# A change to a kernel

A Trainium2 kernel in Tile for eight cores. Each change is traced through the code before it is run; then its result is given, and at the end why.

## The inputs

From the reference program:

~~~python
kernel_name = 'mk_decoder_preln_d1_seqx_r4_683c66'
~~~

The reference program's inputs, by name, type and shape, before any split over the cores:

~~~text
x: bfloat16 [32, 128, 256]
ctx_1024: bfloat16 [32, 128, 256]
L0_attn_Wq: bfloat16 [256, 256]
L0_attn_bq: bfloat16 [256]
L0_attn_Wk: bfloat16 [256, 256]
L0_attn_bk: bfloat16 [256]
L0_attn_Wv: bfloat16 [256, 256]
L0_attn_bv: bfloat16 [256]
L0_attn_Wo: bfloat16 [256, 256]
L0_attn_bo: bfloat16 [256]
L0_xattn_Wq: bfloat16 [256, 256]
L0_xattn_Wk: bfloat16 [256, 256]
L0_xattn_Wv: bfloat16 [256, 256]
L0_ffn_w1_w: bfloat16 [1024, 256]
L0_ffn_w1_s: bfloat16 [1024]
L0_ffn_w2_w: bfloat16 [1024, 256]
L0_ffn_w2_s: bfloat16 [1024]
L0_ffn_h1_w: bfloat16 [1024, 1024]
L0_ffn_h1_s: bfloat16 [1024]
L0_ffn_h2_w: bfloat16 [1024, 1024]
L0_ffn_h2_s: bfloat16 [1024]
L0_ffn_w3_w: bfloat16 [256, 1024]
L0_ffn_w3_s: bfloat16 [256]
~~~

## The kernel

This version passes the check below. Parts that the changes do not touch are left out, as marked.

~~~python
from contextlib import ExitStack
from concourse import mybir
F32 = mybir.dt.float32
BF16 = mybir.dt.bfloat16
ACT = mybir.ActivationFunctionType
ALU = mybir.AluOpType
AX = mybir.AxisListType
ENG = mybir.EngineType
GROUPS = [list(range(8))]
EIGHT = ("core_a", "core_b", "hbm")
NB = 4
def input_shard_spec():
    rows = (EIGHT, None)
    vec = (EIGHT,)
    return {
# ... lines 16 to 19 left out
        "L0_ffn_h1_w": rows,
        "L0_ffn_h2_w": rows,
        "L0_ffn_w3_w": rows,
        "L0_ffn_w1_s": vec,
        "L0_ffn_w2_s": vec,
        "L0_ffn_h1_s": vec,
# ... lines 26 to 45 stand in the diff
        self.rels, self.slot, self.t = 0, None, None
# ... lines 47 to 138 stand in the diff
                    cost += 108
                rows = o.rows
# ... lines 141 to 172 stand in the diff
        for d in o.deps:
            if d.eng != o.eng:
                t = max(t, d.end + (0 if d.eng == "X" else 350 if d.eng == "WIRE" or o.eng == "WIRE" else 190))
            elif o.eng not in ("PE", "WIRE"):
                t = max(t, d.end + 125)
        return t
def kernel(tc, ins, outs):
# ... lines 180 to 183 left out
    def idle(slot, n):
        t = pp.tile([128, 512], F32, name="idle", tag=f"p{slot}", bufs=1)
        for _ in range(n):
            pe.matmul(t[:, 0:128], lhsT=zeros["w"][:], rhs=zeros["w"][:], start=True, stop=True)
    plan = Plan(idle)
    op = plan.op
    with ExitStack() as stack:
# ... lines 191 to 198 left out
        class Buf:
            def __init__(self, shape, dtype, name, bufs):
                self.args = (shape, dtype, name, bufs)
                self.t = None
            def __getitem__(self, k):
                if self.t is None:
                    shape, dtype, name, bufs = self.args
# ... lines 206 to 213 left out
        bias = single([128, 3, 256], BF16, "bias")
# ... lines 215 to 223 left out
        x_bf = single([128, NB, 256], BF16, "x_bf")
        ctx_bf = single([128, NB, 256], BF16, "ctx_bf")
        wnat, nat, came = {}, {}, {}
# ... lines 227 to 243 left out
        bo = single([128, 256], BF16, "bo")
# ... lines 245 to 251 left out
        bv = single([128, 256], BF16, "bv")
# ... lines 253 to 268 left out
        v1 = [single([128, 16, 17], BF16, f"v1_{b}") for b in range(NB)]
        v2 = [single([128, 16, 17], BF16, f"v2_{b}") for b in range(NB)]
        negm = [single([128, 4, 32], BF16, f"negm{i}") for i in range(2 * NB)]
        def mk_band():
# ... lines 273 to 275 left out
        def mk_par():
            dve.tensor_reduce(out=par[:], in_=band[:].rearrange("p j a d -> p a j d"), axis=AX.XY, op=ALU.add)
            dve.tensor_scalar(out=parq[:], in0=par[:], scalar1=0.25, scalar2=None, op0=ALU.mult)
        def mk_causal():
# ... lines 280 to 282 left out
        def mk_ones():
            for t in v1 + v2:
                pool.memset(t[:, :, 16:17], 1.0)
        def mk_sel(j):
            def f():
                if j == 0:
                    pool.memset(esel[:], 0.0)
                pool.affine_select(out=esel[:], in_=esel[:], compare_op=ALU.not_equal, fill=1.0,
                                   base=-32 * j, pattern=[[-1, 4], [0, 128]], channel_multiplier=1)
            return f
        def mk_negm():
# ... lines 294 to 325 stand in the diff
        h1a = single([128, 8, 8, 128], BF16, "h1_all")
        h2m = single([128, 8, 128], BF16, "h2_mine")
        h2a = single([128, 8, 8, 128], BF16, "h2_all")
        w3m = single([128, 8, 32], BF16, "w3_mine")
        w3a = single([128, 8, 8, 32], BF16, "w3_all")
        y = single([128, NB, 256], BF16, "y")
# ... lines 332 to 339 left out
        link, landed = {}, []
        def open_link():
            link["cc"] = stack.enter_context(
                tc.collective(replica_groups=GROUPS, shared_outs=[d for d, _ in shared], sems=len(shared)))
        def send(i):
            cc = link["cc"]
# ... lines 346 to 353 stand in the diff
                if extra is None:
# ... lines 355 to 366 stand in the diff
                        for kb in range(2):
                            c = (w * 2 + kb) * 128
# ... lines 369 to 392 stand in the diff
            rs = Buf([128, 1], F32, "rs", 4)
            xn = Buf([128, 256], BF16, "xn", 4)
            def stats():
                dve.bn_stats(out=st[:], in_=src)
            def aggr():
                dve.bn_aggr(out=mv[:], in_=st[:])
            def eps():
                dve.tensor_scalar(out=ve[:], in0=mv[:, 1:2], scalar1=1e-5, scalar2=None, op0=ALU.add)
            def rstd():
                pool.tensor_tensor(out=rs[:], in0=ve[:], in1=halfneg[:], op=ALU.pow)
# ... lines 403 to 421 stand in the diff
                          start=(kb == 0), stop=(kb == 1 and bi is None))
            if bi is not None:
                pe.matmul(ps[:, 0:256], lhsT=ones[:], rhs=bias[:, bi, :], start=False, stop=True)
        def chan_major(ps, col, xT, w, bi=None):
            for mb in range(2):
                dst = ps[:, col + mb * 128 : col + mb * 128 + 128]
                for kb in range(2):
                    pe.matmul(dst, lhsT=w(kb, mb), rhs=xT[:, kb, :],
                              start=(kb == 0), stop=(kb == 1 and bi is None))
                if bi is not None:
                    pe.matmul(dst, lhsT=bias[:, bi, mb * 128 : mb * 128 + 128], rhs=ones[:], start=False, stop=True)
        def plain(n):
# ... lines 434 to 441 stand in the diff
                chan_major(bk, 0, cT, plain("xattn_Wk"))
            def even():
                (dve.tensor_scalar_mul if ("kT", b) in ON_DVE else act.mul)(flat(kT[:, b, 0]), bk[:, 0:256], 0.25)
            def odd():
                if ("kT1", b) in ON_DVE:
                    dve.tensor_scalar(out=flat(kT[:, b, 1]), in0=bk[:, 0:256], scalar1=parq[:, 1:2], scalar2=None, op0=ALU.mult)
                else:
                    act.mul(out=flat(kT[:, b, 1]), in_=bk[:, 0:256], mul=parq[:, 1:2])
# ... lines 450 to 463 stand in the diff
                    if first:
                        psum(o)
                    for blk in range(2):
                        for pr in range(2):
                            h, c = blk * 8 + j * 2 + pr, (blk * 2 + pr) * 128
                            pe.matmul(o[:, h * 17 : h * 17 + 17], lhsT=pts[j][:, c : c + 128],
                                      rhs=v[:, h, :], start=True, stop=True)
# ... lines 471 to 484 stand in the diff
            qm = Buf([128, 2, 128], BF16, "qm", 3)
            def mqk():
                psum(q)
                chan_major(q, 0, xT, plain("attn_Wq"), 0)
                chan_major(q, 256, xT, plain("attn_Wk"), 1)
            def mv():
                psum(sv)
                tok_major(sv, xT, "attn_Wv", 2 if V_BIAS[b] == "e" else None)
            def vadd(eng, src):
                return lambda: eng.tensor_tensor(out=v1[b][:, :, 0:16], in0=heads(src()), in1=heads(bv[:]), op=ALU.add)
            def phi():
                dve.scalar_tensor_tensor(out=flat(qk[:]), in0=e[:], scalar=1.0, in1=q[:], op0=ALU.min, op1=ALU.max)
            def odd():
                if b in ODD_ACT:
# ... lines 499 to 520 stand in the diff
                    for p in range(2):
                        for j in range(4):
                            if blk == 0 and p == 0:
                                psum(sb[j])
                            g = slice(32 * j, 32 * j + (32 if p else 16))
                            c = (blk * 2 + p) * 128
# ... lines 527 to 537 stand in the diff
                return lambda: act.copy(out=flat(pts[j][:]), in_=sb[j][:])
            def on_sbuf(j):
                return lambda: dve.tensor_tensor(out=flat(pts[j][:]), in0=flat(pts[j][:]), in1=flat(causal[:]), op=ALU.mult)
            def on_pool(j):
                return lambda: pool.affine_select(out=pts[j][:], in_=pts[j][:], compare_op=ALU.is_ge, fill=0.0,
                                                  base=0, pattern=[[0, 4], [1, 128]], channel_multiplier=-1)
            done = {}
            for how in "pds":
                for j in range(4):
# ... lines 547 to 559 stand in the diff
                def __init__(self, p):
# ... lines 561 to 568 stand in the diff
            def floor():
                dve.tensor_scalar(out=den[:], in0=hv(o)[:, :, 16:17], scalar1=1e-6, scalar2=None, op0=ALU.add)
            def inv():
                dve.reciprocal(out=rec[:], in_=den[:])
# ... lines 573 to 605 stand in the diff
                    for p in range(2):
                        for j in range(4):
                            if blk == 0 and p == 0:
                                psum(sb[j])
                            g = slice(32 * j, 32 * j + (32 if p else 16))
# ... lines 611 to 623 stand in the diff
                    return lambda: dve.tensor_reduce(out=nm[:, j, 0:4], in_=sb[j][:].rearrange("p (s k) -> p s k", s=4),
                                                     axis=AX.X, op=ALU.max, negate=True)
                tb = Bank("mm", BF16)
                nmT = Buf([128, 128], BF16, "nmT", 3)
                def mt():
                    psum(tb)
                    pe.transpose(tb[:, 0:128], flat(nm[:]), ident[:])
                def scores():
# ... lines 632 to 638 left out
                def shift():
                    for s in range(4):
                        for j in js:
                            g = slice(32 * j, 32 * j + 32)
                            pe.matmul(ab[j][:, s * 128 : s * 128 + 128], lhsT=esel[g, s, :], rhs=nmT[g, :],
# ... lines 644 to 660 stand in the diff
                dve.reciprocal(out=rec[:], in_=hv(o)[:, :, 16:17])
            def norm():
                dve.tensor_tensor(out=heads(ao[:]), in0=hv(o)[:, :, 0:16],
                                  in1=rec[:].broadcast_to([128, 16, 16]), op=ALU.mult)
# ... lines 665 to 675 stand in the diff
            hB = single([128, 8, 128], BF16, f"hB{b}")
# ... lines 677 to 683 stand in the diff
                    psum(ps)
                    for i in range(2):
                        for w in range(2):
                            c = (w * 2 + i) * 128
                            for kb in range(2):
                                pe.matmul(ps[:, c : c + 128], lhsT=fa[:, m0 + i, w, kb, :], rhs=x3T[:, b, kb, :],
                                          start=(kb == 0), stop=(kb == 1))
                def half():
                    dve.scalar_tensor_tensor(out=flat(t[:]), in0=flat(g[:]), scalar=1.0, in1=ps[:, 0:256],
                                             op0=ALU.add, op1=ALU.mult)
                def gate():
                    dve.tensor_tensor(out=flat(hA[:, m0 : m0 + 2, :]), in0=ps[:, 256:512], in1=flat(t[:]), op=ALU.mult)
                def up():
# ... lines 697 to 711 stand in the diff
                    def mm(k0, ps=ps, m0=m0):
                        def fn():
                            if k0 == 0:
                                psum(ps)
                            for i in range(4):
                                for kb in (k0, k0 + 1):
                                    pe.matmul(ps[:, i * 128 : i * 128 + 128], lhsT=wa[:, m0 + i, kb, :], rhs=src[:, kb, :],
                                              start=(kb == 0 and i == 0), stop=(kb == 7 and i == 3))
                        return fn
                    def gelu(ps=ps, m0=m0):
# ... lines 722 to 734 stand in the diff
                    def fn():
                        if k0 == 0:
                            psum(ps)
                        for kb in range(k0, k1):
                            pe.matmul(ps[:, 0 : c1 - c0], lhsT=hC[:, kb, :], rhs=w3a[:, c0 // 32 : c1 // 32, kb, :],
                                      start=(kb == 0), stop=(kb == 7))
                    return fn
                def add(ps=ps, c0=c0, c1=c1):
                    dve.tensor_tensor(out=y[:, b, c0:c1], in0=ps[:, 0 : c1 - c0], in1=x2[:, b, c0:c1], op=ALU.add)
                def give(i=i, c0=c0, c1=c1):
                    send(4 + b + i)
# ... lines 746 to 756 stand in the diff
        prep("attn_Wo", "Wo")
        prep("xattn_Wk", "xWk")
        prep("xattn_Wv", "xWv")
        prep("xattn_Wq", "xWq")
# ... lines 761 to 763 left out
        for b in range(NB):
            kr, vr = ctx_side(b)
            x3.append(attn2(b, attn1(b), kr, vr))
# ... lines 767 to 771 stand in the diff
~~~

## The check

Each version is built for the chip and then run in the instruction-level simulator with its race detector on. The run must end, and the outputs must be finite and agree with the reference within bounds. A version can fail by a data race, a semaphore race, a deadlock, NaN or inf, wrong values, a read of memory that it has not written, or a refusal by the build. The simulator fills memory that was never written with NaN and refuses most reads of bytes that still belong to an earlier tile. Tile gives a tile its slot at its first write; tiles of one tag take their slots in the order in which the code first writes them, while other ready work may be reordered; a deadlock over slots is found when the kernel is built.

## Change 1, to the kernel above

~~~diff
--- before.py
+++ after.py
@@ -26,20 +26,42 @@
         "L0_ffn_h2_s": vec,
         "L0_ffn_w3_s": vec,
     }
-STAGGER = 12000
-SWITCH, ROWS = 3000, 0
-ORDER = {}
-for _n in ("ln1", "qk", "v1", "s1", "mask1", "pv1", "o1", "ln2", "q2", "l2", "max2", "st2", "exp2", "pv2", "ln3",
-           "ctxk", "ctxv", "silu", "h1", "h2", "w3", "fw"):
-    ORDER.update({(_n, _b): 0 for _b in range(NB)})
-ORDER.update({_n: 0 for _n in ("Wq", "Wk", "Wv", "Wo", "xWk", "xWv", "xWq")})
-ON_DVE = {"Wq"}
-MASKS = ["ddps"] * NB
-X2_POOL = set()
-GATE_POOL = set()
-V_BIAS = ["e"] * NB
+ON_DVE = {
+    ("aT", 3), ("cT", 0), ("cT", 2), ("kT", 3), ("nmT", 0), ("nmT", 1), ("nmT", 2), ("nmT", 3), ("q2", 0),
+    ("q2", 3), ("x3T", 1), ("xT1", 3), ("xT2", 1), ("xT2", 3), "Wk", "Wo",
+}
+MASKS = ["dspp", "dppp", "dppp", "dppp"]
+X2_POOL = {2}
+GATE_POOL = {(0, 0), (0, 2), (0, 4), (0, 6), (1, 0), (1, 2), (1, 4), (1, 6)}
+V_BIAS = ["e", "e", "e", "p"]
 ODD_ACT = set()
-HALVES = set()
+HALVES = {0}
+SEQUENCE = [
+    0, 9, 1, 2, 3, 52, 10, 53, 54, 134, 14, 55, 11, 135, 12, 136, 15, 56, 137, 13, 57, 138, 58, 212, 139, 59, 213,
+    140, 214, 290, 215, 205, 291, 145, 60, 206, 4, 216, 141, 146, 292, 61, 63, 142, 62, 127, 5, 217, 24, 65, 25, 64,
+    143, 66, 83, 128, 18, 67, 16, 71, 45, 69, 68, 17, 72, 144, 70, 74, 46, 218, 75, 147, 73, 19, 7, 148, 30, 76, 77,
+    149, 219, 293, 78, 79, 153, 150, 80, 22, 151, 155, 47, 81, 152, 40, 82, 48, 35, 84, 154, 49, 220, 85, 156, 165,
+    157, 158, 159, 86, 20, 23, 160, 243, 87, 161, 21, 88, 26, 162, 89, 221, 27, 50, 6, 132, 51, 90, 163, 133, 210,
+    28, 222, 8, 164, 91, 294, 211, 225, 29, 226, 92, 322, 295, 166, 229, 233, 93, 223, 227, 167, 230, 94, 231, 31,
+    228, 168, 224, 95, 169, 32, 232, 96, 170, 36, 296, 98, 171, 301, 37, 297, 97, 33, 34, 105, 99, 101, 298, 38,
+    234, 106, 235, 236, 237, 100, 302, 238, 102, 172, 303, 109, 239, 104, 173, 240, 107, 103, 108, 299, 241, 110,
+    242, 113, 114, 111, 300, 244, 174, 129, 112, 245, 115, 175, 130, 246, 116, 304, 176, 117, 305, 247, 41, 118,
+    308, 248, 207, 119, 131, 283, 309, 310, 120, 39, 249, 121, 208, 122, 312, 306, 123, 42, 250, 209, 177, 124, 43,
+    178, 307, 284, 251, 313, 182, 125, 252, 288, 311, 126, 314, 315, 179, 253, 289, 362, 254, 181, 367, 365, 180,
+    363, 316, 372, 368, 364, 370, 185, 369, 375, 366, 183, 373, 317, 377, 318, 184, 371, 319, 186, 44, 374, 380,
+    320, 378, 387, 376, 321, 187, 379, 388, 188, 381, 323, 190, 191, 389, 324, 189, 192, 325, 285, 255, 326, 287,
+    256, 327, 390, 260, 328, 382, 391, 258, 383, 259, 384, 257, 385, 286, 193, 261, 386, 194, 263, 262, 195, 264,
+    196, 397, 266, 197, 392, 198, 393, 199, 200, 329, 398, 201, 265, 399, 202, 268, 330, 269, 270, 267, 400, 331,
+    203, 271, 401, 272, 394, 204, 273, 274, 395, 275, 407, 412, 396, 276, 332, 413, 277, 402, 278, 415, 414, 279,
+    408, 403, 410, 409, 416, 422, 333, 411, 280, 417, 423, 404, 425, 281, 424, 334, 418, 405, 335, 282, 432, 426,
+    336, 420, 406, 464, 419, 433, 338, 465, 421, 456, 337, 460, 457, 466, 434, 467, 461, 435, 462, 458, 427, 436,
+    463, 428, 459, 339, 429, 430, 340, 452, 431, 341, 342, 453, 343, 442, 454, 347, 455, 443, 473, 468, 346, 469,
+    345, 470, 344, 444, 348, 349, 350, 351, 474, 352, 353, 475, 354, 476, 355, 445, 477, 356, 357, 471, 358, 437,
+    359, 438, 472, 360, 439, 361, 446, 483, 484, 485, 493, 478, 494, 479, 495, 497, 496, 486, 498, 501, 499, 487,
+    505, 500, 502, 440, 503, 506, 480, 504, 441, 507, 481, 508, 447, 482, 448, 488, 449, 489, 450, 514, 451, 490,
+    509, 491, 515, 492, 510, 511, 512, 516, 513, 517, 524, 518, 525, 519, 520, 521, 522, 526, 523, 527, 529, 528,
+    534, 530, 535, 531, 536, 532, 537, 533, 538,
+]
 class Bank:
     def __init__(self, kind, dtype=F32):
         self.kind, self.dtype = kind, dtype
@@ -47,92 +69,46 @@
     def __getitem__(self, k):
         return self.t[k]
 class Op:
-    def __init__(self, eng, cost, fn, deps, prio, acq, rel, table, rows):
-        self.eng, self.cost, self.fn, self.deps, self.prio = eng, cost, fn, deps, prio
+    def __init__(self, eng, cost, fn, deps, acq, rel, table, rows):
+        self.eng, self.cost, self.fn, self.deps = eng, cost, fn, deps
         self.acq, self.rel, self.table, self.rows = acq, rel, table, rows
-        self.end, self.due = None, 0
+        self.end = None
 class Plan:
     KINDS = {"mm": (0, 1, 2, 3), "f": (2, 3, 0, 1), "s": (4, 5, 6, 7)}
     def __init__(self, idle):
         self.ops = []
         self.idle = idle
-    def op(self, eng, cost, fn, deps=(), prio=0, acq=(), rel=(), table=None, rows=False):
-        o = Op(eng, cost, fn, [d for d in deps if d is not None], (prio, len(self.ops)), list(acq), list(rel), table, rows)
+    def op(self, eng, cost, fn, deps=(), acq=(), rel=(), table=None, rows=False):
+        o = Op(eng, cost, fn, [d for d in deps if d is not None], list(acq), list(rel), table, rows)
         for b in o.rel:
             b.rels += 1
         self.ops.append(o)
         return o
     def at(self, t):
-        o = Op("X", 0, None, [], (0, 0), [], [], None, False)
+        o = Op("X", 0, None, [], [], [], None, False)
         o.end = t
         return o
-    def order(self):
+    def order(self, sequence):
         free = {e: 0.0 for e in ("PE", "ACT", "DVE", "POOL", "WIRE")}
         slot_free = [0.0] * 8
         table, rows = "exp", False
         s_left = sum(1 for o in self.ops if any(b.kind == "s" for b in o.acq))
-        f_begun = False
         out = []
-        users = {}
-        for o in reversed(self.ops):
-            o.way = o.cost + 190 + max(getattr(o, "way", 0), o.due)
-            for d in o.deps:
-                d.way = max(getattr(d, "way", 0), o.way)
-        for o in self.ops:
-            o.prio = (o.prio[0] - o.way, o.prio[1])
-            o.missing = 0
-            for d in o.deps:
-                if d.eng != "X":
-                    o.missing += 1
-                    users.setdefault(id(d), []).append(o)
-        ready = [o for o in self.ops if o.missing == 0]
-        for o in ready:
-            o.after = self.after(o)
-        def slots_for(banks):
-            pick, t = [], 0.0
-            for b in banks:
-                allowed = list(self.KINDS[b.kind])
-                if b.kind == "f" and s_left == 0:
-                    allowed += self.KINDS["s"]
-                allowed = [i for i in allowed if i not in pick]
-                if not allowed:
-                    return None, None
-                i = min(allowed, key=lambda i: slot_free[i])
-                if slot_free[i] == float("inf"):
-                    return None, None
-                pick.append(i)
-                t = max(t, slot_free[i])
-            return pick, t
-        while ready:
-            best = {}
-            for o in ready:
-                t = max(free[o.eng], o.after)
-                pick = []
-                if o.acq:
-                    pick, tb = slots_for(o.acq)
-                    if pick is None:
-                        continue
-                    t = max(t, tb + 190)
-                best.setdefault(o.eng, []).append((t, o, pick))
-            choice = None
-            for e, cand in best.items():
-                t0 = min(c[0] for c in cand)
-                now = [c for c in cand if c[0] <= t0 + 60]
-                c = min(now, key=lambda c: self.rank(c[1], table, rows))
-                soon = [h for h in cand if h[1].prio < c[1].prio and t0 + 60 < h[0] < c[0] + c[1].cost - 60 and h[0] < t0 + 350]
-                if soon:
-                    h = min(soon, key=lambda h: self.rank(h[1], table, rows))
-                    c = min((x for x in now if x[0] + x[1].cost <= h[0] + 60), key=lambda x: self.rank(x[1], table, rows), default=h)
-                if choice is None or c[0] < choice[0]:
-                    choice = c
-            t, o, pick = choice
+        for i in sequence:
+            o = self.ops[i]
+            t, pick = max(free[o.eng], self.after(o)), []
+            for b in o.acq:
+                allowed = self.KINDS[b.kind] + (self.KINDS["s"] if b.kind == "f" and s_left == 0 else ())
+                pick.append(min((i for i in allowed if i not in pick), key=lambda i: slot_free[i]))
+                t = max(t, slot_free[pick[-1]] + 190)
+            assert t < float("inf"), "no bank"
             cost = o.cost
             if o.eng == "PE":
                 begun = max(free["PE"], 700)
                 n = int((t - begun - 50) / 107 if t < 5000 else (t - begun - 100) * 0.85 / 66)
                 unused = [i for i in range(8) if i not in pick and slot_free[i] <= begun]
                 if n > 0 and unused:
-                    out.append(Op("PE", 0, lambda n=n, i=unused[0]: self.idle(i, n), [], 0, [], [], None, False))
+                    out.append(lambda n=n, i=unused[0]: self.idle(i, n))
                 if t < 5000:
                     cost *= 1.62
                 if o.rows and not rows:
@@ -141,32 +117,19 @@
             if o.table and o.table != table:
                 cost += 1283
                 table = o.table
-            o.start = t
             o.end = t + cost
             free[o.eng] = o.end
             for b, i in zip(o.acq, pick):
                 b.slot, b.done = i, 0.0
                 slot_free[i] = float("inf")
-                f_begun = f_begun or b.kind == "f"
-            if any(b.kind == "s" for b in o.acq):
-                s_left -= 1
+            s_left -= any(b.kind == "s" for b in o.acq)
             for b in o.rel:
                 b.rels -= 1
                 b.done = max(b.done, o.end)
                 if b.rels == 0:
                     slot_free[b.slot] = b.done
-            ready.remove(o)
-            for u in users.get(id(o), ()):
-                u.missing -= 1
-                if u.missing == 0:
-                    u.after = self.after(u)
-                    ready.append(u)
-            out.append(o)
+            out.append(o.fn)
         return out
-    @staticmethod
-    def rank(o, table, rows):
-        late = SWITCH if o.table and o.table != table else ROWS if o.rows and not rows else 0
-        return o.prio[0] + late, o.prio[1]
     @staticmethod
     def after(o):
         t = 0.0
@@ -294,32 +257,32 @@
             for b in range(NB):
                 for t in negm[2 * b : 2 * b + (2 if b in HALVES else 1)]:
                     pool.memset(t[:], 0.0)
-        c_band = op("POOL", 1057, mk_band, prio=0)
-        c_par = op("DVE", 399, mk_par, [c_band], prio=0)
-        c_causal = op("POOL", 1165, mk_causal, prio=0)
-        c_ones = op("POOL", 568, mk_ones, [c_causal], prio=0)
-        c_sel = [op("POOL", 579 if j else 1165, mk_sel(j), [plan.at(7000)], prio=0) for j in range(4)]
-        c_negm = op("POOL", 540 + 135 * len(HALVES), mk_negm, [plan.at(7000)], prio=0)
+        c_band = op("POOL", 1057, mk_band)
+        c_par = op("DVE", 399, mk_par, [c_band])
+        c_causal = op("POOL", 1165, mk_causal)
+        c_ones = op("POOL", 568, mk_ones, [c_causal])
+        c_sel = [op("POOL", 1165, mk_sel(0), [plan.at(7000)])]
+        c_sel += [op("POOL", 579, mk_sel(j), c_sel[:]) for j in range(1, 4)]
+        c_negm = op("POOL", 540 + 135 * len(HALVES), mk_negm, [plan.at(7000)])
         wT, wready = {}, {}
-        def evac(key, prio, n, dst, src, deps, rel, half=False):
+        def evac(key, n, dst, src, deps, rel, half=False):
             if key in ON_DVE:
                 cost = (n / 1.92 if half else n / 0.96) + 66
-                return op("DVE", cost, lambda: dve.tensor_copy(out=dst(), in_=src()), deps, prio, rel=rel)
-            return op("ACT", n / 1.2 + 51, lambda: act.copy(out=dst(), in_=src()), deps, prio, rel=rel)
+                return op("DVE", cost, lambda: dve.tensor_copy(out=dst(), in_=src()), deps, rel=rel)
+            return op("ACT", n / 1.2 + 51, lambda: act.copy(out=dst(), in_=src()), deps, rel=rel)
         def flat(t):
             return t.rearrange("p a b -> p (a b)")
         def prep(n, key):
             wT[n] = single([128, 2, 256], BF16, n + "T")
             b = Bank("mm", BF16)
-            prio = ORDER[key]
             def mm():
                 psum(b)
                 for kb in range(2):
                     for mb in range(2):
                         c = kb * 256 + mb * 128
                         pe.transpose(b[:, c : c + 128], wnat[n][:, mb, kb * 128 : kb * 128 + 128], ident[:])
-            t = op("PE", 264, mm, [came[n]], prio, acq=[b])
-            wready[n] = evac(key, prio, 512, lambda: flat(wT[n][:]), lambda: b[:, 0:512], [t], [b], True)
+            t = op("PE", 264, mm, [came[n]], acq=[b])
+            wready[n] = evac(key, 512, lambda: flat(wT[n][:]), lambda: b[:, 0:512], [t], [b], True)
         fm = single([128, 2, 2, 128], BF16, "w12_mine")
         fa = single([128, 8, 2, 2, 128], BF16, "w12_all")
         h1m = single([128, 8, 128], BF16, "h1_mine")
@@ -346,8 +309,8 @@
             d, s = shared[i]
             inc = cc.remote_dma_broadcast_einops(d, s, remote_sem=cc.sems[i], repeat="R p f -> S p R f")
             cc.wait_inc(cc.sems[i], inc, acquire=[d])
-        c_link = op("POOL", 200, open_link, prio=0)
-        def scaled(n, prio, extra=None):
+        c_link = op("POOL", 200, open_link)
+        def scaled(n, extra=None):
             t, s = nat[n]
             o = single(list(t.shape), BF16, n + "sc")
             def f():
@@ -355,12 +318,11 @@
                     dve.tensor_scalar(out=o[:], in0=t[:], scalar1=s[:], scalar2=None, op0=ALU.mult)
                 else:
                     dve.tensor_scalar(out=o[:], in0=t[:], scalar1=s[:], scalar2=extra, op0=ALU.mult, op1=ALU.mult)
-            return o, op("DVE", 129 + t.shape[1] * 0.261, f, [came[n]], prio)
+            return o, op("DVE", 129 + t.shape[1] * 0.261, f, [came[n]])
         def ffn_weight(i):
             b = Bank("mm", BF16)
-            prio = ORDER["fw", i]
             if i == 0:
-                srcs = [scaled("w1", prio, 0.5), scaled("w2", prio)]
+                srcs = [scaled("w1", 0.5), scaled("w2")]
                 def mm():
                     psum(b)
                     for w, (o, _) in enumerate(srcs):
@@ -369,24 +331,24 @@
                             pe.transpose(b[:, c : c + 128], o[:, kb * 128 : kb * 128 + 128], ident[:])
                 cols, dst = 512, shared[0][1]
             else:
-                srcs = [scaled(("h1", "h2", "w3")[i - 1], prio)]
+                srcs = [scaled(("h1", "h2", "w3")[i - 1])]
                 p = 32 if i == 3 else 128
                 cols, dst = 8 * p, shared[i][1]
                 def mm():
                     psum(b)
                     for kb in range(8):
                         pe.transpose(b[:, kb * p : kb * p + p], srcs[0][0][:, kb * 128 : kb * 128 + 128], ident[0:p, 0:p])
-            t = op("PE", 260 if i == 0 else 500, mm, [o for _, o in srcs], prio, acq=[b])
-            e = evac(("fw", i), prio, cols, lambda: dst, lambda: b[:, 0:cols], [t], [b], True)
-            g = op("POOL", 100, lambda: send(i), [e, c_link], prio)
-            landed.append(op("WIRE", cols * 5.69, lambda: None, [g], prio))
+            t = op("PE", 260 if i == 0 else 500, mm, [o for _, o in srcs], acq=[b])
+            e = evac(("fw", i), cols, lambda: dst, lambda: b[:, 0:cols], [t], [b], True)
+            g = op("POOL", 100, lambda: send(i), [e, c_link])
+            landed.append(op("WIRE", cols * 5.69, lambda: None, [g]))
         x1 = single([128, NB, 256], F32, "x1")
         x2 = single([128, NB, 256], F32, "x2")
         kT = single([128, NB, 2, 2, 128], BF16, "kT")
         x3T = single([128, NB, 2, 128], BF16, "x3T")
         def heads(t):
             return t.rearrange("p (h d) -> p h d", h=16)
-        def layernorm(src, deps, prio, cost=323):
+        def layernorm(src, deps, cost=323):
             st = Buf([128, 6], F32, "st", 4)
             mv = Buf([128, 2], F32, "mv", 4)
             ve = Buf([128, 1], F32, "ve", 4)
@@ -403,19 +365,19 @@
             def norm():
                 dve.tensor_scalar(out=xn[:], in0=src, scalar1=mv[:, 0:1], scalar2=rs[:],
                                   op0=ALU.subtract, op1=ALU.mult)
-            a = op("DVE", 335, stats, deps, prio)
-            a = op("DVE", 75, aggr, [a], prio)
-            a = op("DVE", 70, eps, [a], prio)
-            r = op("POOL", 505, rstd, [a], prio - 60)
-            return xn, op("DVE", cost, norm, [r], prio)
-        def flip(src, ready, dst, prio, key):
+            a = op("DVE", 335, stats, deps)
+            a = op("DVE", 75, aggr, [a])
+            a = op("DVE", 70, eps, [a])
+            r = op("POOL", 505, rstd, [a])
+            return xn, op("DVE", cost, norm, [r])
+        def flip(src, ready, dst, key):
             b = Bank("mm", BF16)
             def mm():
                 psum(b)
                 for kb in range(2):
                     pe.transpose(b[:, kb * 128 : kb * 128 + 128], src[:, kb * 128 : kb * 128 + 128], ident[:])
-            t = op("PE", 130, mm, ready, prio, acq=[b])
-            return evac(key, prio, 256, dst, lambda: b[:, 0:256], [t], [b], True)
+            t = op("PE", 130, mm, ready, acq=[b])
+            return evac(key, 256, dst, lambda: b[:, 0:256], [t], [b], True)
         def tok_major(ps, xT, w, bi=None):
             for kb in range(2):
                 pe.matmul(ps[:, 0:256], lhsT=xT[:, kb, :], rhs=wT[w][:, kb, :],
@@ -434,8 +396,7 @@
             return lambda kb, mb: wT[n][:, kb, mb * 128 : mb * 128 + 128]
         def ctx_side(b):
             cT = Buf([128, 2, 128], BF16, "cT", 3)
-            pk, pw = ORDER["ctxk", b], ORDER["ctxv", b]
-            f = flip(ctx_bf[:, b, :], [came["ctx"]], lambda: flat(cT[:]), min(pk, pw), ("cT", b))
+            f = flip(ctx_bf[:, b, :], [came["ctx"]], lambda: flat(cT[:]), ("cT", b))
             bk, bv = Bank("mm"), Bank("mm")
             def mk():
                 psum(bk)
@@ -450,14 +411,15 @@
             def mv():
                 psum(bv)
                 tok_major(bv, cT, "xattn_Wv")
-            t = op("PE", 264, mk, [f, wready["xattn_Wk"]], pk, acq=[bk])
-            k = [op("DVE", 335, even, [t], pk, rel=[bk]) if ("kT", b) in ON_DVE else op("ACT", 264, even, [t], pk, rel=[bk]),
-                 op("DVE", 394, odd, [t, c_par], pk, rel=[bk]) if ("kT1", b) in ON_DVE
-                 else op("ACT", 357, odd, [t, c_par], pk, rel=[bk])]
-            t = op("PE", 264, mv, [f, wready["xattn_Wv"]], pw, acq=[bv])
-            v = evac(("v2", b), pw, 256, lambda: v2[b][:, :, 0:16], lambda: heads(bv[:, 0:256]), [t, c_ones], [bv])
+            t = op("PE", 264, mk, [f, wready["xattn_Wk"]], acq=[bk])
+            k = [op("DVE", 335, even, [t], rel=[bk]) if ("kT", b) in ON_DVE
+                 else op("ACT", 264, even, [t], rel=[bk]),
+                 op("DVE", 394, odd, [t, c_par], rel=[bk]) if ("kT1", b) in ON_DVE
+                 else op("ACT", 357, odd, [t, c_par], rel=[bk])]
+            t = op("PE", 264, mv, [f, wready["xattn_Wv"]], acq=[bv])
+            v = evac(("v2", b), 256, lambda: v2[b][:, :, 0:16], lambda: heads(bv[:, 0:256]), [t, c_ones], [bv])
             return k, v
-        def pv(pts, ready, extra, v, prio):
+        def pv(pts, ready, extra, v):
             o = Bank("mm")
             def mm(j, first):
                 def fn():
@@ -471,14 +433,14 @@
                 return fn
             ts = []
             for i, j in enumerate(ready):
-                ts.append(op("PE", 86, mm(j, i == 0), [ready[j], extra] + ts[-1:], prio, acq=[o] if i == 0 else ()))
+                ts.append(op("PE", 86, mm(j, i == 0), [ready[j], extra] + ts[-1:], acq=[o] if i == 0 else ()))
             return o, ts[-1]
         def hv(o):
             return o[:, 0:272].rearrange("p (h e) -> p h e", e=17)
         def attn1(b):
-            xn, r = layernorm(x_bf[:, b, :], [came["x"]], ORDER["ln1", b], 256)
+            xn, r = layernorm(x_bf[:, b, :], [came["x"]], 256)
             xT = Buf([128, 2, 128], BF16, "xT", 4)
-            f = flip(xn, [r], lambda: flat(xT[:]), ORDER["ln1", b], ("xT1", b))
+            f = flip(xn, [r], lambda: flat(xT[:]), ("xT1", b))
             q, sv = Bank("mm"), Bank("mm")
             e = Buf([128, 512], BF16, "e", 2)
             qk = Buf([128, 4, 128], BF16, "qk", 3)
@@ -499,22 +461,21 @@
                     act.mul(out=qm[:], in_=qk[:, 0:2, :], mul=par[:, 1:2])
                 else:
                     dve.tensor_scalar(out=qm[:], in0=qk[:, 0:2, :], scalar1=par[:, 1:2], scalar2=None, op0=ALU.mult)
-            prio = ORDER["qk", b]
-            t = op("PE", 792, mqk, [f, wready["attn_Wq"], wready["attn_Wk"], came["bias"]], prio, acq=[q])
+            t = op("PE", 792, mqk, [f, wready["attn_Wq"], wready["attn_Wk"], came["bias"]], acq=[q])
             x = op("ACT", 571, lambda: act.activation(out=e[:], in_=q[:], func=ACT.Exp, bias=minus[:]),
-                   [t], prio, table="exp")
-            ph = op("DVE", 602, phi, [x], prio, rel=[q])
-            ph = op("ACT", 400, odd, [ph, c_par], prio) if b in ODD_ACT else op("DVE", 196, odd, [ph, c_par], prio)
-            pw = ORDER["v1", b]
-            t = op("PE", 393 if V_BIAS[b] == "e" else 264, mv, [f, wready["attn_Wv"]], pw, acq=[sv])
+                   [t], table="exp")
+            ph = op("DVE", 602, phi, [x], rel=[q])
+            ph = (op("ACT", 400, odd, [ph, c_par]) if b in ODD_ACT
+                  else op("DVE", 196, odd, [ph, c_par]))
+            t = op("PE", 393 if V_BIAS[b] == "e" else 264, mv, [f, wready["attn_Wv"]], acq=[sv])
             if V_BIAS[b] == "e":
-                vr = evac(("v1", b), pw, 256, lambda: v1[b][:, :, 0:16], lambda: heads(sv[:, 0:256]), [t, c_ones], [sv])
+                vr = evac(("v1", b), 256, lambda: v1[b][:, :, 0:16], lambda: heads(sv[:, 0:256]), [t, c_ones], [sv])
             elif V_BIAS[b] == "v":
-                vr = op("DVE", 335, vadd(dve, lambda: sv[:, 0:256]), [t, c_ones, came["bo"]], pw, rel=[sv])
+                vr = op("DVE", 335, vadd(dve, lambda: sv[:, 0:256]), [t, c_ones, came["bo"]], rel=[sv])
             else:
                 vb = Buf([128, 256], BF16, "vb", 2)
-                vr = evac(("v1", b), pw, 256, lambda: vb[:], lambda: sv[:, 0:256], [t], [sv])
-                vr = op("POOL", 623, vadd(pool, lambda: vb[:]), [vr, c_ones, came["bo"]], pw)
+                vr = evac(("v1", b), 256, lambda: vb[:], lambda: sv[:, 0:256], [t], [sv])
+                vr = op("POOL", 623, vadd(pool, lambda: vb[:]), [vr, c_ones, came["bo"]])
             sb = [Bank("s") for j in range(4)]
             def ms(blk):
                 def fn():
@@ -527,11 +488,9 @@
                             pe.matmul(sb[j][:, c : c + 128], lhsT=qk[g, 2 + blk, :],
                                       rhs=qm[g, blk, :] if p else qk[g, blk, :], start=True, stop=True)
                 return fn
-            prio = ORDER["s1", b]
-            t = op("PE", 132, ms(0), [ph], prio, acq=sb, rows=True)
-            t = op("PE", 132, ms(1), [t], prio, rows=True)
+            t = op("PE", 132, ms(0), [ph], acq=sb, rows=True)
+            t = op("PE", 132, ms(1), [t], rows=True)
             pts = [Buf([128, 4, 128], BF16, "pt", 12) for j in range(4)]
-            prio = ORDER["mask1", b]
             def on_dve(j):
                 return lambda: dve.tensor_tensor(out=flat(pts[j][:]), in0=sb[j][:], in1=flat(causal[:]), op=ALU.mult)
             def on_act(j):
@@ -547,13 +506,13 @@
                     if MASKS[b][j] != how:
                         continue
                     if how == "d":
-                        done[j] = op("DVE", 602, on_dve(j), [t, c_causal], prio, rel=[sb[j]])
+                        done[j] = op("DVE", 602, on_dve(j), [t, c_causal], rel=[sb[j]])
                         continue
-                    c = op("ACT", 478, on_act(j), [t], prio, rel=[sb[j]])
+                    c = op("ACT", 478, on_act(j), [t], rel=[sb[j]])
                     if how == "p":
-                        done[j] = op("POOL", 579, on_pool(j), [c], prio - 55)
+                        done[j] = op("POOL", 579, on_pool(j), [c])
                     else:
-                        done[j] = op("DVE", 335, on_sbuf(j), [c, c_causal], prio)
+                        done[j] = op("DVE", 335, on_sbuf(j), [c, c_causal])
             ranks = sorted(range(4), key=lambda j: "dps".index(MASKS[b][j]))
             done = {j: done[j] for j in ranks}
             class Flat:
@@ -561,8 +520,7 @@
                     self.p = p
                 def __getitem__(self, k):
                     return flat(self.p[:])[k]
-            prio = ORDER["pv1", b]
-            o, t = pv([Flat(p) for p in pts], done, vr, v1[b], prio)
+            o, t = pv([Flat(p) for p in pts], done, vr, v1[b])
             den = Buf([128, 16, 1], F32, "den", 2)
             rec = Buf([128, 16, 1], F32, "rec", 2)
             ao = Buf([128, 256], BF16, "ao", 3)
@@ -573,33 +531,31 @@
             def norm():
                 dve.tensor_tensor(out=heads(ao[:]), in0=hv(o)[:, :, 0:16],
                                   in1=rec[:].broadcast_to([128, 16, 16]), op=ALU.mult)
-            n = op("DVE", 81, floor, [t], prio)
-            n = op("DVE", 169, inv, [n], prio)
-            n = op("DVE", 335, norm, [n], prio, rel=[o])
+            n = op("DVE", 81, floor, [t])
+            n = op("DVE", 169, inv, [n])
+            n = op("DVE", 335, norm, [n], rel=[o])
             aT = Buf([128, 2, 128], BF16, "aT", 3)
-            prio = ORDER["o1", b]
-            f = flip(ao, [n], lambda: flat(aT[:]), prio, ("aT", b))
+            f = flip(ao, [n], lambda: flat(aT[:]), ("aT", b))
             w = Bank("mm")
             def mo():
                 psum(w)
                 tok_major(w, aT, "attn_Wo")
             xr = op("POOL", 623, lambda: pool.tensor_tensor(out=x1[:, b, :], in0=x_bf[:, b, :], in1=bo[:], op=ALU.add),
-                    [r, came["bo"]], ORDER["ln1", b] + 5)
-            t = op("PE", 264, mo, [f, wready["attn_Wo"]], prio, acq=[w])
+                    [r, came["bo"]])
+            t = op("PE", 264, mo, [f, wready["attn_Wo"]], acq=[w])
             return op("DVE", 335, lambda: dve.tensor_tensor(out=x1[:, b, :], in0=w[:, 0:256], in1=x1[:, b, :], op=ALU.add),
-                      [t, xr], prio, rel=[w])
+                      [t, xr], rel=[w])
         def attn2(b, ready, kr, vr):
-            xn, r = layernorm(x1[:, b, :], [ready], ORDER["ln2", b])
+            xn, r = layernorm(x1[:, b, :], [ready])
             xT = Buf([128, 2, 128], BF16, "xT", 4)
-            f = flip(xn, [r], lambda: flat(xT[:]), ORDER["ln2", b], ("xT2", b))
+            f = flip(xn, [r], lambda: flat(xT[:]), ("xT2", b))
             qb = Bank("mm")
             q = Buf([128, 2, 128], BF16, "q2", 3)
             def mq():
                 psum(qb)
                 chan_major(qb, 0, xT, plain("xattn_Wq"))
-            prio = ORDER["q2", b]
-            t = op("PE", 264, mq, [f, wready["xattn_Wq"]], prio, acq=[qb])
-            qr = evac(("q2", b), prio, 256, lambda: flat(q[:]), lambda: qb[:, 0:256], [t], [qb])
+            t = op("PE", 264, mq, [f, wready["xattn_Wq"]], acq=[qb])
+            qr = evac(("q2", b), 256, lambda: flat(q[:]), lambda: qb[:, 0:256], [t], [qb])
             sb = [Bank("s") for j in range(4)]
             def ml(blk):
                 def fn():
@@ -611,13 +567,11 @@
                             c = (blk * 2 + p) * 128
                             pe.matmul(sb[j][:, c : c + 128], lhsT=q[g, blk, :], rhs=kT[g, b, p, blk, :], start=True, stop=True)
                 return fn
-            prio = ORDER["l2", b]
-            t = op("PE", 132, ml(0), [qr] + kr, prio, acq=sb, rows=True)
-            t = op("PE", 132, ml(1), [t], prio, rows=True)
+            t = op("PE", 132, ml(0), [qr] + kr, acq=sb, rows=True)
+            t = op("PE", 132, ml(1), [t], rows=True)
             parts = [(0, 1), (2, 3)] if b in HALVES else [(0, 1, 2, 3)]
             ab = [Bank("s") for j in range(4)]
             pts = [Buf([128, 512], BF16, "pt2", 12) for j in range(4)]
-            prio = ORDER["max2", b]
             def cross(js, nm):
                 rows = slice(32 * js[0], 32 * js[-1] + 32)
                 def mx(j):
@@ -644,17 +598,16 @@
                                       start=False, stop=(s == 3))
                 def ex(j):
                     return lambda: act.activation(out=pts[j][:], in_=ab[j][:], func=ACT.Exp)
-                m = [op("DVE", 598, mx(j), [t, c_negm], ORDER["max2", b], rel=[sb[j]]) for j in js]
-                u = op("PE", 66, mt, m, ORDER["max2", b], acq=[tb])
-                nr = evac(("nmT", b), ORDER["max2", b], 128, lambda: nmT[rows, :], lambda: tb[rows, 0:128], [u], [tb], True)
-                u = op("PE", 264 if len(js) == 4 else 200, scores, m, ORDER["st2", b], acq=[ab[j] for j in js], rows=True)
-                u = op("PE", 264 if len(js) == 4 else 172, shift, [u, nr] + c_sel, ORDER["st2", b], rows=True)
-                return {j: op("ACT", 478, ex(j), [u], ORDER["exp2", b], rel=[ab[j]], table="exp") for j in js}
+                m = [op("DVE", 598, mx(j), [t, c_negm], rel=[sb[j]]) for j in js]
+                u = op("PE", 66, mt, m, acq=[tb])
+                nr = evac(("nmT", b), 128, lambda: nmT[rows, :], lambda: tb[rows, 0:128], [u], [tb], True)
+                u = op("PE", 264 if len(js) == 4 else 200, scores, m, acq=[ab[j] for j in js], rows=True)
+                u = op("PE", 264 if len(js) == 4 else 172, shift, [u, nr] + c_sel, rows=True)
+                return {j: op("ACT", 478, ex(j), [u], rel=[ab[j]], table="exp") for j in js}
             done = {}
             for i, js in enumerate(parts):
                 done.update(cross(js, negm[b * 2 + i]))
-            prio = ORDER["pv2", b]
-            o, t = pv(pts, done, vr, v2[b], prio)
+            o, t = pv(pts, done, vr, v2[b])
             rec = Buf([128, 16, 1], F32, "rec", 2)
             ao = Buf([128, 256], F32, "ao2", 2)
             def inv():
@@ -665,11 +618,12 @@
             def add():
                 eng = pool if b in X2_POOL else dve
                 eng.tensor_tensor(out=x2[:, b, :], in0=ao[:], in1=x1[:, b, :], op=ALU.add)
-            n = op("DVE", 165, inv, [t], prio)
-            n = op("DVE", 335, norm, [n], prio, rel=[o])
-            n = op("POOL", 650, add, [n], prio - 60) if b in X2_POOL else op("DVE", 335, add, [n], prio)
-            xn, r = layernorm(x2[:, b, :], [n], ORDER["ln3", b])
-            return flip(xn, [r], lambda: flat(x3T[:, b]), ORDER["ln3", b], ("x3T", b))
+            n = op("DVE", 165, inv, [t])
+            n = op("DVE", 335, norm, [n], rel=[o])
+            n = (op("POOL", 650, add, [n]) if b in X2_POOL
+                 else op("DVE", 335, add, [n]))
+            xn, r = layernorm(x2[:, b, :], [n])
+            return flip(xn, [r], lambda: flat(x3T[:, b]), ("x3T", b))
         outv = out.rearrange("(r b) s d -> b s r d", r=8)
         def ffn(b, ready):
             hA = single([128, 8, 128], BF16, f"hA{b}")
@@ -677,7 +631,6 @@
             hC = hA
             def silu(m0):
                 ps = Bank("f")
-                prio = ORDER["silu", b]
                 g = Buf([128, 2, 128], F32, "g", 3)
                 t = Buf([128, 2, 128], F32, "t", 3)
                 def mm():
@@ -697,15 +650,15 @@
                     act.copy(out=flat(u[:]), in_=ps[:, 256:512])
                 def gate_pool():
                     pool.tensor_tensor(out=flat(hA[:, m0 : m0 + 2, :]), in0=flat(u[:]), in1=flat(t[:]), op=ALU.mult)
-                a = op("PE", 528, mm, [ready, landed[0]], prio, acq=[ps])
-                h = op("ACT", 264, lambda: act.activation(out=flat(g[:]), in_=ps[:, 0:256], func=ACT.Tanh), [a], prio)
-                h = op("DVE", 335, half, [h], prio, rel=[ps])
+                a = op("PE", 528, mm, [ready, landed[0]], acq=[ps])
+                h = op("ACT", 264, lambda: act.activation(out=flat(g[:]), in_=ps[:, 0:256], func=ACT.Tanh), [a])
+                h = op("DVE", 335, half, [h], rel=[ps])
                 if (b, m0) in GATE_POOL:
                     u = Buf([128, 2, 128], F32, "u", 3)
-                    c = op("ACT", 264, up, [a], prio, rel=[ps])
-                    return op("POOL", 650, gate_pool, [h, c], prio - 50)
-                return op("DVE", 335, gate, [h], prio, rel=[ps])
-            def layer(wa, src, deps, dst, prio, there):
+                    c = op("ACT", 264, up, [a], rel=[ps])
+                    return op("POOL", 650, gate_pool, [h, c])
+                return op("DVE", 335, gate, [h], rel=[ps])
+            def layer(wa, src, deps, dst, there):
                 done = []
                 for m0 in (0, 4):
                     ps = Bank("f")
@@ -722,13 +675,12 @@
                         act.activation(out=flat(dst[:, m0 : m0 + 4, :]), in_=ps[:], func=ACT.Gelu)
                     t = None
                     for i in range(4):
-                        t = op("PE", 528, mm(2 * i), [t, deps[i], there], prio, acq=[ps] if i == 0 else ())
-                    done.append(op("ACT", 478, gelu, [t], prio, rel=[ps], table="gelu"))
+                        t = op("PE", 528, mm(2 * i), [t, deps[i], there], acq=[ps] if i == 0 else ())
+                    done.append(op("ACT", 478, gelu, [t], rel=[ps], table="gelu"))
                 return [done[0], done[0], done[1], done[1]]
             d = [silu(m0) for m0 in range(0, 8, 2)]
-            d = layer(h1a, hA, d, hB, ORDER["h1", b], landed[1])
-            d = layer(h2a, hB, d, hC, ORDER["h2", b], landed[2])
-            prio = ORDER["w3", b]
+            d = layer(h1a, hA, d, hB, landed[1])
+            d = layer(h2a, hB, d, hC, landed[2])
             for i, (c0, c1) in enumerate([(0, 128), (128, 256)] if b == NB - 1 else [(0, 256)]):
                 ps = Bank("f")
                 def mm(k0, k1, ps=ps, c0=c0, c1=c1):
@@ -746,11 +698,11 @@
                     if c1 == 256:
                         sp.dma_start(out=outv[b], in_=every[b][:])
                 n = c1 - c0
-                t = op("PE", n * 2.06, mm(0, 4), [d[0], landed[3]], prio, acq=[ps])
-                t = op("PE", n * 2.06, mm(4, 8), [t, d[2]], prio)
-                t = op("DVE", 66 + n / 0.96, add, [t], prio, rel=[ps])
-                g = op("POOL", 100, give, [t], prio)
-                op("WIRE", n * 5.69, lambda: None, [g], prio).due = (NB - 1 - b) * STAGGER
+                t = op("PE", n * 2.06, mm(0, 4), [d[0], landed[3]], acq=[ps])
+                t = op("PE", n * 2.06, mm(4, 8), [t, d[2]])
+                t = op("DVE", 66 + n / 0.96, add, [t], rel=[ps])
+                g = op("POOL", 100, give, [t])
+                op("WIRE", n * 5.69, lambda: None, [g])
         prep("attn_Wq", "Wq")
         prep("attn_Wk", "Wk")
         prep("attn_Wv", "Wv")
@@ -767,5 +719,5 @@
         for b in range(NB):
             ffn(b, x3[b])
         with tc.manual_schedule(engines={ENG.PE, ENG.Activation, ENG.DVE, ENG.Pool}):
-            for o in plan.order():
-                o.fn()
+            for issue in plan.order(SEQUENCE):
+                issue()
~~~

### Trace

1. Diff in order.
- Constants: `STAGGER`, `SWITCH`, `ROWS`, `ORDER` go; `ON_DVE`, `MASKS`, `X2_POOL`, `GATE_POOL`, `V_BIAS`, `HALVES` get new values; `SEQUENCE` is new.
- `Op`, `Plan.op`, `Plan.at`: `prio` and `due` dropped.
- `Plan.order(sequence)`: replays a fixed list, picks PSUM slots p0..p7, and returns callables instead of ops.
- `c_sel` gains a dependency; `evac`, `prep`, `scaled`, `ffn_weight`, `layernorm`, `flip`, `pv`, `attn1`, `attn2`, `ffn` lose `prio`.
- Newly reached tags: `u` (3 slots), `vb` (2 slots), a second `nmT` and `negm` for batch 0.
- The tail calls `issue()` rather than `o.fn()`.

2. Signatures. `Op("X", 0, None, [], [], [], None, False)` has eight arguments against `eng, cost, fn, deps, acq, rel, table, rows`. They fit. `out` now holds `o.fn` and the idle lambda, both callable without arguments. The inner generator's `i` is its own scope; `for b, i in zip` overwrites the outer `i` only after `o` is fetched. `self.KINDS[...] + (... else ())` adds tuples. No leftover `prio`, `ORDER` or `o.start` is printed.

3. Do the numbers in `SEQUENCE` name the intended ops? Counting creations: 0 band, 1 par, 2 causal, 3 ones, 4-7 sel, 8 negm, 9 link, preps 10-23. With four calls of `ffn_weight` in lines 761-763 (left out), those are 24-29, 30-34, 35-39, 40-44. Batch 0 is 45-126 (HALVES gives two `cross` calls), batch 1 127-204, batch 2 205-282, batch 3 283-361 (its `"p"` bias adds one op). The feed-forwards are 362-406, 407-451 (five ops per pooled silu), 452-492 and 493-538. The list ends at 538, so the count agrees with the new constants.

4. Is it a topological order? A dependency not yet issued has `end = None`, and `after` would raise on it, except where both ops are on PE.
- First trips: 59 needs 58, 11, 13; all precede. 65 needs 62. 74 needs 71 and 64. 75 to 77 follow masks 68, 70, 73 in the `ranks` order j = 0, 2, 3, 1.
- Middle: 102 needs 101, 100 and sel 4, 5, 6, 7; 6 is the last, and comes just after 50. 113 needs 103 and 51. 177 needs 176, 130, 131. 362 needs 126 and wire 29. 387 needs gate 366 and wire 34; 388 needs 371, 389 needs 376, 390 needs 381.
- Crossed halves: 397 needs 386; 399 needs 391; 402 needs 396 and 44; 403 needs 401.
- Last: 447 needs 441, 448 needs 446, 521 needs 518, 529 needs 523, 530 needs 528, and 535 follows 534. All hold.

5. `c_sel += [... c_sel[:] ...]`: the list is built before `+=` extends it, so each of 5-7 depends on op 4 alone. The memset of `esel` is in op 4, which precedes 5, 7, 6. The three selects write in either order with the same final pattern.

6. Can `assert t < float("inf"), "no bank"` fire? Slots 0-3 carry both `mm` and `f`, so the held count must stay at four or less.
- Start: 217 is taken with 141, 63 and 127 held: four. Then 143, 64, 128 release. At 45: 217, 18, 16, 45, four; 17 releases before 74.
- Middle: 223 joins 295, 166, 93: four. 234 joins 301, 297, 99: four, after which 100 and 302 release. 372 joins 313, 362, 367: four; 364 and 365 release 362, 369 and 370 release 367. 377 joins 313, 372, 183: four.
- Late: 382 joins 387, 191, 285; 269 joins 397, 392, 330; 203 comes after 331; 402 joins 407, 412, 332; 460 joins 432, 464, 456; 427 comes after 466 and 467 release 464. Never five.
- Scores 342 leaves `s_left` zero and opens 4-7 to `f`. At 348 only 442, 473, 468 can hold low slots, so one is free.

7. The `s` slots: 147 takes four after 71, 67, 69, 72. 101 takes two when 98, 97 and 105 have given back three; 109 takes two after 106. 304 follows 111 and 112; 185 follows 179-182; 255 follows 189. 334 follows 265-268. It holds.

8. Do the `Buf` rings deadlock? Nothing in `order` models them, so a first write that finds no free slot, placed ahead of an older tile's last read in program order, could wait on work queued behind it.
- `cT`, 3 slots: writes 206, 128, 46, 284. At the fourth, 284, the last reads of the three older tiles are 50, 129 and 207; all stand before 284.
- `xT`, 4: writes 58, 140, 218, 92, 296, 174, 252, 331. 252 needs a free slot; 93, 219 and 223 are issued before it.
- `e`, 2: 298 needs 143, issued. `qk`, 3: 299 needs 66. `pt`, 12: batch 3 replaces batch 0, read by 74-77.
- `rec`, 2, shared by both attentions: 79, 161, 239, 117, 318, 195, 273, 352. 117 needs 162, 318 needs 240, 195 needs 118, 352 needs 196; each precedes.
- `nmT`, 3, now five tiles: 100, 108, 184, 262, 341. 262 needs 102, 341 needs 110.
- `t`, 3: 379 needs 366; 409 needs 376; 462 needs 426; 507 needs 496. `u`, 3: 380 needs 366, 415 needs 371, 425 needs 381, 420 needs 416. `g`: 461 needs 419, issued before it.
- `st`, `mv`, `ve`, `rs`, `xn`: 86 needs 53; 90 and 294 both stand before 121 and 328. No ring blocks.

9. Newly taken branches and operands. `gate_pool` reads `u` and `t`, both SBUF; `up` on ACT moves the PSUM half first, so GpSimd touches no PSUM, as the Trainium skill's PSUM page requires. `half` and `up` are both in `rel=[ps]`; `tanh` precedes `half` by dependency. The pooled `add` reads `ao` and `x1`, SBUF. `vadd(pool, ...)` reads `vb` and `bv`; the load of `bv` is in the left-out lines behind `came["bo"]`.

10. HALVES for batch 0: does `shift` read unwritten `nmT` rows? The parts write `nmT[0:64]` and `nmT[64:128]`; `g` stays within the part's `js`. The transpose reads the whole of `negm[0]` and `negm[1]`, which op 8 zeroes (`2 * b + 2`) before 97. Each row tile j keeps its own bank `ab[j]`. The opening of `scores` is left out.

11. `hC = hA`: 401 and 396 overwrite what layer one reads. Both follow 391 and 386, which end those reads. The pattern repeats for 441 and 523.

12. New space is `u` 3 × 1 KiB and `vb` 2 × 512 B per partition, small growth. Sends run 28, 33, 38, 43, then 405, 450, 491, 532, 537, in one order on every core, after link op 9.

13. Weighing: no ordering, bank or ring fault was found. The riskiest new access is the ring reuse under a frozen order, tightest at `cT` op 284, with 207 standing earlier in `SEQUENCE`. Remaining doubt lies in left-out lines. A pass is forecast.

Verdict before the run: it passes the check (chance of passing: 92 in 100).

### Result

The version passed the check.

## Why change 1 passed

A near version read memory that it had not written, or went out of bounds:

~~~text
concourse.bass_interp.WorkerFailure: Worker process crashed during simulation: 1 (exit code 1), 2 (exit code 1), 3 (exit code 1), 5 (exit code 1), 7 (exit code 1), 8 (exit code 1)
Worker 1 raised RuntimeError: Attempt to read data for sbuf tensor every3_199 (id: 64) accessed memory that's partially uninitialized
(The other workers' errors are in this exception's `raised`, and on stderr.)
~~~

From that version to this one:

~~~diff
--- before.py
+++ after.py
@@ -28,38 +28,38 @@
     }
 ON_DVE = {
-    ("aT", 2), ("aT", 3), ("cT", 1), ("cT", 3), ("kT1", 0), ("nmT", 0), ("q2", 0), ("q2", 1), ("q2", 3), ("v1", 1),
-    ("v2", 1), ("x3T", 2), ("xT1", 0), ("xT1", 1), ("xT1", 2), ("xT2", 0), ("xT2", 3), "Wv",
+    ("aT", 3), ("cT", 0), ("cT", 2), ("kT", 3), ("nmT", 0), ("nmT", 1), ("nmT", 2), ("nmT", 3), ("q2", 0),
+    ("q2", 3), ("x3T", 1), ("xT1", 3), ("xT2", 1), ("xT2", 3), "Wk", "Wo",
 }
-MASKS = ["ddps", "dppp", "dppp", "dppp"]
-X2_POOL = {0}
-GATE_POOL = {(0, 0), (0, 2), (1, 0), (1, 2), (2, 0), (2, 2), (3, 0), (3, 2)}
-V_BIAS = ["e", "e", "e", "e"]
-ODD_ACT = {1, 2, 3}
+MASKS = ["dspp", "dppp", "dppp", "dppp"]
+X2_POOL = {2}
+GATE_POOL = {(0, 0), (0, 2), (0, 4), (0, 6), (1, 0), (1, 2), (1, 4), (1, 6)}
+V_BIAS = ["e", "e", "e", "p"]
+ODD_ACT = set()
 HALVES = {0}
 SEQUENCE = [
-    0, 2, 1, 9, 3, 52, 10, 53, 54, 133, 12, 55, 11, 134, 14, 135, 13, 56, 136, 211, 57, 58, 212, 59, 213, 289, 214,
-    137, 15, 282, 138, 60, 215, 63, 283, 8, 139, 18, 290, 61, 64, 140, 4, 19, 291, 62, 24, 216, 65, 25, 141, 217,
-    66, 144, 6, 69, 67, 45, 16, 71, 70, 68, 46, 72, 17, 82, 73, 142, 74, 75, 76, 292, 22, 77, 47, 143, 78, 5, 79,
-    23, 146, 49, 242, 80, 48, 147, 30, 81, 218, 7, 148, 154, 150, 83, 35, 149, 31, 152, 84, 151, 219, 85, 20, 153,
-    86, 32, 87, 145, 88, 220, 155, 156, 21, 157, 158, 126, 33, 89, 164, 26, 221, 127, 34, 287, 159, 27, 90, 160,
-    224, 161, 225, 288, 131, 28, 91, 230, 232, 162, 92, 226, 50, 231, 93, 228, 293, 227, 128, 132, 51, 94, 40, 129,
-    229, 95, 222, 130, 105, 294, 320, 223, 36, 104, 295, 233, 234, 37, 296, 97, 96, 235, 236, 297, 106, 38, 108,
-    237, 107, 100, 238, 29, 163, 109, 239, 98, 165, 110, 99, 298, 240, 101, 111, 300, 166, 102, 41, 241, 167, 103,
-    243, 168, 112, 299, 244, 113, 114, 115, 42, 169, 39, 302, 116, 301, 170, 204, 117, 303, 205, 284, 43, 171, 308,
-    118, 209, 310, 286, 172, 206, 309, 173, 119, 306, 174, 120, 121, 304, 175, 122, 207, 245, 176, 285, 307, 177,
-    123, 208, 311, 180, 305, 210, 124, 125, 179, 312, 360, 181, 365, 363, 178, 361, 313, 44, 314, 370, 366, 362,
-    368, 184, 367, 371, 364, 315, 182, 246, 374, 316, 183, 247, 317, 369, 185, 372, 375, 383, 248, 189, 373, 378,
-    186, 249, 318, 376, 188, 379, 377, 187, 380, 319, 250, 381, 251, 190, 191, 252, 382, 192, 193, 384, 194, 195,
-    385, 196, 386, 253, 197, 321, 387, 254, 198, 199, 255, 322, 393, 200, 256, 388, 323, 389, 324, 258, 390, 201,
-    391, 257, 202, 394, 392, 325, 259, 326, 395, 203, 260, 327, 403, 261, 417, 406, 404, 413, 418, 405, 396, 419,
-    414, 407, 408, 415, 397, 262, 416, 409, 263, 411, 421, 410, 265, 420, 328, 412, 426, 329, 330, 422, 331, 266,
-    423, 267, 424, 264, 427, 425, 332, 333, 268, 269, 270, 334, 271, 428, 336, 429, 272, 431, 335, 430, 432, 337,
-    433, 273, 338, 434, 274, 339, 340, 275, 435, 341, 276, 436, 277, 342, 278, 437, 438, 279, 280, 398, 281, 343,
-    346, 451, 344, 456, 454, 345, 446, 452, 399, 447, 453, 449, 460, 448, 457, 455, 400, 441, 461, 458, 450, 347,
-    348, 462, 349, 439, 350, 401, 351, 464, 440, 402, 463, 465, 352, 469, 353, 459, 470, 354, 355, 471, 356, 442,
-    357, 472, 443, 358, 466, 444, 473, 445, 467, 359, 499, 468, 503, 500, 489, 501, 504, 494, 502, 490, 505, 492,
-    479, 497, 506, 495, 480, 496, 481, 491, 482, 493, 474, 483, 498, 475, 512, 507, 508, 509, 510, 513, 511, 514,
-    515, 517, 516, 476, 477, 522, 478, 523, 524, 484, 485, 518, 486, 519, 487, 520, 488, 525, 521, 526, 527, 532,
-    533, 528, 534, 529, 535, 530, 536, 531,
+    0, 9, 1, 2, 3, 52, 10, 53, 54, 134, 14, 55, 11, 135, 12, 136, 15, 56, 137, 13, 57, 138, 58, 212, 139, 59, 213,
+    140, 214, 290, 215, 205, 291, 145, 60, 206, 4, 216, 141, 146, 292, 61, 63, 142, 62, 127, 5, 217, 24, 65, 25, 64,
+    143, 66, 83, 128, 18, 67, 16, 71, 45, 69, 68, 17, 72, 144, 70, 74, 46, 218, 75, 147, 73, 19, 7, 148, 30, 76, 77,
+    149, 219, 293, 78, 79, 153, 150, 80, 22, 151, 155, 47, 81, 152, 40, 82, 48, 35, 84, 154, 49, 220, 85, 156, 165,
+    157, 158, 159, 86, 20, 23, 160, 243, 87, 161, 21, 88, 26, 162, 89, 221, 27, 50, 6, 132, 51, 90, 163, 133, 210,
+    28, 222, 8, 164, 91, 294, 211, 225, 29, 226, 92, 322, 295, 166, 229, 233, 93, 223, 227, 167, 230, 94, 231, 31,
+    228, 168, 224, 95, 169, 32, 232, 96, 170, 36, 296, 98, 171, 301, 37, 297, 97, 33, 34, 105, 99, 101, 298, 38,
+    234, 106, 235, 236, 237, 100, 302, 238, 102, 172, 303, 109, 239, 104, 173, 240, 107, 103, 108, 299, 241, 110,
+    242, 113, 114, 111, 300, 244, 174, 129, 112, 245, 115, 175, 130, 246, 116, 304, 176, 117, 305, 247, 41, 118,
+    308, 248, 207, 119, 131, 283, 309, 310, 120, 39, 249, 121, 208, 122, 312, 306, 123, 42, 250, 209, 177, 124, 43,
+    178, 307, 284, 251, 313, 182, 125, 252, 288, 311, 126, 314, 315, 179, 253, 289, 362, 254, 181, 367, 365, 180,
+    363, 316, 372, 368, 364, 370, 185, 369, 375, 366, 183, 373, 317, 377, 318, 184, 371, 319, 186, 44, 374, 380,
+    320, 378, 387, 376, 321, 187, 379, 388, 188, 381, 323, 190, 191, 389, 324, 189, 192, 325, 285, 255, 326, 287,
+    256, 327, 390, 260, 328, 382, 391, 258, 383, 259, 384, 257, 385, 286, 193, 261, 386, 194, 263, 262, 195, 264,
+    196, 397, 266, 197, 392, 198, 393, 199, 200, 329, 398, 201, 265, 399, 202, 268, 330, 269, 270, 267, 400, 331,
+    203, 271, 401, 272, 394, 204, 273, 274, 395, 275, 407, 412, 396, 276, 332, 413, 277, 402, 278, 415, 414, 279,
+    408, 403, 410, 409, 416, 422, 333, 411, 280, 417, 423, 404, 425, 281, 424, 334, 418, 405, 335, 282, 432, 426,
+    336, 420, 406, 464, 419, 433, 338, 465, 421, 456, 337, 460, 457, 466, 434, 467, 461, 435, 462, 458, 427, 436,
+    463, 428, 459, 339, 429, 430, 340, 452, 431, 341, 342, 453, 343, 442, 454, 347, 455, 443, 473, 468, 346, 469,
+    345, 470, 344, 444, 348, 349, 350, 351, 474, 352, 353, 475, 354, 476, 355, 445, 477, 356, 357, 471, 358, 437,
+    359, 438, 472, 360, 439, 361, 446, 483, 484, 485, 493, 478, 494, 479, 495, 497, 496, 486, 498, 501, 499, 487,
+    505, 500, 502, 440, 503, 506, 480, 504, 441, 507, 481, 508, 447, 482, 448, 488, 449, 489, 450, 514, 451, 490,
+    509, 491, 515, 492, 510, 511, 512, 516, 513, 517, 524, 518, 525, 519, 520, 521, 522, 526, 523, 527, 529, 528,
+    534, 530, 535, 531, 536, 532, 537, 533, 538,
 ]
 class Bank:
~~~

The easiest break was the last batch's output. Its `w3` stage has two halves, each ending in `g = op("POOL", 100, give, [t])` and a wire op: 529 to 533 and 534 to 538. No dependency joins the two gives. The second also issues `sp.dma_start(out=outv[b], in_=every[b][:])`, which reads both halves of `every[3]`. `cc.wait_inc(cc.sems[i], inc, acquire=[d])` executes nothing; it makes later accesses of its buffer wait (settled fact). The read must therefore stand after both sends in program order, and only the list provides that: `531, 536, 532, 537, 533, 538` puts give 532 before give 537.

The near version has two ops fewer (`MASKS` of batch 0, `V_BIAS` of batch 3), so its gives are 530 and 535. Its tail `534, 529, 535, 530, 536, 531` issues 535, with the DMA, before 530. The DMA waits for the second half's count only, and `every3_199` is reported as "partially uninitialized". The rule comes from the code and the settled fact. The rest of this list is topologically sound, never needs a fifth low bank and blocks no ring.

On a chip. No chip run of this version is shown, and a pass in the simulator leaves that open.

The trace in hindsight. The forecast was right. Step 12 lists the deciding sends "532, 537" in that order, but it did not say that the second give reads the whole of `every[b][:]` or that no dependency fixes the order. Step 13 is false in "The riskiest new access is the ring reuse": the access at risk is the output DMA in give 537, kept right by 532 standing earlier. Nor is `cT` op 284 the tightest reuse by place in the list: 207 stands 23 places before it, while 419 stands only 12 places before 461, a pair that step 8 itself names. The op numbering and the bank counts recount as stated. Steps 3, 9 and 10 touched left-out lines (the `ffn_weight` calls, the `bv` load, the opening of `scores`); the result settles those doubts for the simulator.

To carry over. When a fixed issue list replaces a scheduler, look for pairs with no dependency whose order still matters: a read guarded by `acquire=` must stand in program order after the `wait_inc` of every send that fills the bytes it reads.
